# A change to a kernel

A Trainium2 kernel in Tile for eight cores. Each change is traced through the code before it is run; then its result is given, and at the end why.

## The kernel

This version passes the check below.

~~~python
import math
from contextlib import ExitStack
import concourse.bass as bass
import concourse.tile as tile
from concourse import mybir
from concourse.libnrt import (
    PhysicalAddress,
    get_dma_mask_from_physical,
    logical_to_physical_core_id,
)
BF = mybir.dt.bfloat16
F32 = mybir.dt.float32
ALU = mybir.AluOpType
ACT = mybir.ActivationFunctionType
AX = mybir.AxisListType
ET = mybir.EngineType
P = 128
NH = 8
MAGIC = 12582912.0
GROUP = [list(range(8))]
def input_shard_spec():
    pair = ("core_a", "core_b")
    every = ("core_a", "core_b", "hbm")
    spec = {
        "x": (pair, None, None),
        "ctx_2048": (pair, None, None),
        "L0_xattn_o_w": ("hbm", None),
        "L0_ffn_w1": (every, None),
        "L0_ffn_w3": (every, None),
        "L0_ffn_w2": (every, None),
    }
    for n in ("q", "k", "v", "ki", "vi"):
        spec[f"L0_xattn_{n}_w"] = (None, "hbm")
        spec[f"L0_xattn_{n}_b"] = ("hbm",)
    for n in ("nq_s", "nkt_s", "nki_s"):
        spec[f"L0_xattn_{n}"] = ("hbm",)
    return spec
def _target(arm, rank):
    base = arm.logical - arm.logical % 8
    phys = logical_to_physical_core_id(base + rank, arm.node_id_4)
    pa = PhysicalAddress.from_phys(phys, node_id=arm.node_id_4)
    return pa, get_dma_mask_from_physical(int(arm) % 128, phys)
def kernel(tc, ins, outs):
    nc = tc.nc
    with ExitStack() as es:
        _body(tc, nc, ins, outs[0], es)
def _body(tc, nc, ins, out, es):
    x = ins["x"]
    ctx = ins["ctx_2048"]
    W = {n: ins[f"L0_xattn_{n}_w"] for n in ("q", "k", "v", "ki", "vi", "o")}
    w1, w2, w3 = ins["L0_ffn_w1"], ins["L0_ffn_w2"], ins["L0_ffn_w3"]
    hh = nc.sync.partition_id() & 1
    cp = es.enter_context(tc.sbuf_pool(name="const", bufs=1))
    wp = es.enter_context(tc.sbuf_pool(name="work", bufs=2))
    absr = cp.tile([1, 8, 4], F32, name="absr")
    wall = cp.tile([P, 8, 2112], BF, name="wall")
    ssr = cp.tile([P, 8], F32, name="ssr")
    colr = cp.tile([P, 4], F32, name="colr")
    por = [cp.tile([P, 512], F32, name=f"por{i}") for i in range(2)]
    fin = [cp.tile([P, 7, 256], BF, name=f"fin{i}") for i in range(4)]
    es.enter_context(tc.manual_schedule(engines={ET.PE, ET.Activation, ET.DVE, ET.Pool}))
    ones = cp.tile([P, P], BF, name="ones")
    nc.vector.memset(ones[:], 1.0)
    zeros = cp.tile([P, 8], BF, name="zeros")
    nc.vector.memset(zeros[:], 0.0)
    ident = cp.tile([P, P], BF, name="ident")
    nc.gpsimd.memset(ident[:], 0.0)
    nc.gpsimd.affine_select(
        out=ident[:], in_=ident[:], compare_op=ALU.not_equal, fill=1.0,
        base=0, pattern=[[-1, P]], channel_multiplier=1)
    onesf = cp.tile([P, P], F32, name="onesf")
    nc.vector.memset(onesf[:], 1.0)
    epsb = cp.tile([P, 4], F32, name="epsb")
    nc.vector.memset(epsb[:, 0:1], 1e-5)
    nc.vector.memset(epsb[:, 1:2], 2048 * 1e-6)
    nc.vector.memset(epsb[:, 2:3], math.log(2048.0 / math.sqrt(128.0)))
    nc.vector.memset(epsb[:, 3:4], -MAGIC)
    mhalf = cp.tile([P, 1], F32, name="mhalf")
    nc.vector.memset(mhalf[:], -0.5)
    ind = cp.tile([P, 4, 2], BF, name="ind")
    nc.vector.memset(ind[:, 0:2, 0:1], 1.0)
    nc.vector.memset(ind[:, 0:2, 1:2], 0.0)
    nc.vector.memset(ind[:, 2:4, 0:1], 0.0)
    nc.vector.memset(ind[:, 2:4, 1:2], 1.0)
    nc.vector.memset(ind[0:1, 2, 0:1], 1.0)
    nc.vector.memset(ind[0:1, 2, 1:2], 0.0)
    for f in fin[:3]:
        nc.vector.memset(f[:], 0.0)
    nc.scalar.preload_act_table_set("natural_log_exp_and_others")
    vec = cp.tile([64, P], BF, name="vec")
    for i, n in ((2, "ki_b"), (5, "nq_s"), (7, "nki_s"), (1, "k_b"), (6, "nkt_s"),
                 (0, "q_b"), (3, "v_b"), (4, "vi_b")):
        (nc.scalar if i in (2, 5, 7, 1) else nc.gpsimd).dma_start(
            out=vec[8 * i:8 * i + 8, :],
            in_=ins[f"L0_xattn_{n}"].rearrange("(h p) -> h p", p=P))
    cx = cp.tile([P, 4, 512], BF, name="cx", tag="cx")
    for i in range(2):
        nc.sync.dma_start(
            out=cx[:, 2 * i:2 * i + 2, :],
            in_=ctx[0, i * 256:(i + 1) * 256].rearrange("(t p) d -> p t d", p=P))
    wt = {}
    def loadw(n, a, b):
        if n not in wt:
            wt[n] = cp.tile([P, 4, 1024], BF, name=f"w{n}", tag=f"w{n}")
        nc.sync.dma_start(out=wt[n][:, :, a:b], in_=W[n].rearrange("(c p) n -> p c n", p=P)[:, :, a:b])
    xs = cp.tile([P, 4, 512], BF, name="xs")
    for i, off in ((0, hh * 256), (1, 256 - hh * 256)):
        nc.sync.dma_start(
            out=xs[:].rearrange("p (t s) d -> p s t d", s=2)[:, i],
            in_=x[0, bass.ds(off, 256), :].rearrange("(t p) d -> p t d", p=P))
    for a, b in ((0, 256), (256, 512), (512, 1024)):
        loadw("ki", a, b)
        loadw("k", a, b)
    loadw("q", 0, 512)
    loadw("q", 512, 1024)
    n1 = cp.tile([P, 2, 512], BF, name="n1")
    n3 = cp.tile([P, 2, 512], BF, name="n3")
    n2 = cp.tile([64, 1408], BF, name="n2")
    nc.sync.dma_start(out=n1[:, 0, :], in_=w1[0:128, :])
    nc.sync.dma_start(out=n1[0:48, 1, :], in_=w1[128:176, :])
    nc.sync.dma_start(out=n3[:, 0, :], in_=w3[0:128, :])
    nc.sync.dma_start(out=n3[0:48, 1, :], in_=w3[128:176, :])
    nc.sync.dma_start(out=n2[:], in_=w2[:, :])
    for n in ("vi", "v"):
        loadw(n, 0, 512)
        loadw(n, 512, 1024)
    ow = cp.tile([P, NH, 512], BF, name="ow")
    nc.sync.dma_start(out=ow[:], in_=W["o"].rearrange("(h p) n -> p h n", p=P))
    ob = cp.tile([P, 512], BF, name="ob")
    nc.sync.dma_start(out=ob[:], in_=ins["L0_xattn_o_b"][:].partition_broadcast(P))
    kT = cp.tile([P, NH, 512], BF, name="kT", tag="kT")
    qT = cp.tile([P, NH, 512], BF, name="qT")
    aT = cp.tile([P, NH, 512], BF, name="aT")
    sso = cp.tile([P, 8], F32, name="sso")
    cT = cp.tile([P, 4, 512], BF, name="cT", tag="cT")
    xT = cp.tile([P, 4, 512], BF, name="xT", tag="xT")
    vA = cp.tile([P, 3, NH, 129], BF, name="vA")
    vM = cp.tile([P, NH, 258], BF, name="vM")
    mean = cp.tile([P, 4], F32, name="mean")
    mean127 = cp.tile([P, 4], F32, name="mean127")
    wr = cp.tile([P, 2112], BF, name="wr")
    wm = cp.tile([P, 2112], BF, name="wm")
    xb = cp.tile([P, 2, 512], F32, name="xb", tag="xn")
    nc.gpsimd.memset(fin[3][:], 0.0)
    nc.gpsimd.memset(vA[:, :, :, 128:129], 1.0)
    nc.gpsimd.memset(vM[:, :, 0:129], 0.0)
    nc.gpsimd.memset(vM[0:1, :, 128:129], 1.0)
    nc.gpsimd.memset(vM[:, :, 257:258], 1.0)
    nc.gpsimd.memset(vM[0:1, :, 257:258], 0.0)
    cc = es.enter_context(tc.collective(
        replica_groups=GROUP,
        shared_outs=[absr[:], wall[:], ssr[:], colr[:]] + [b[:] for b in por + fin],
        sems=10,
    ))
    s_abs, s_w, s_ss, s_col, s_p0, s_p1, *s_fin = cc.sems
    s_po = (s_p0, s_p1)
    def to_pair(buf_out, buf_in, sem):
        for arm in tc.SwitchCoreId([ET.Pool], n=128):
            pa, mask = _target(arm, (arm.logical % 8) ^ 1)
            cc.remote_dma(
                buf_out, buf_in, remote_sem=sem, pid=pa.pnc,
                routing_id=pa.rid, dma_engine_mask=mask,
            )
    def from_pair(buf_out, sem):
        cc.wait_inc(sem, 16, acquire=[buf_out])
    def to_rank0(i, buf_in):
        for arm in tc.SwitchCoreId([ET.Pool], n=128):
            me = arm.logical % 8
            if me:
                pa, mask = _target(arm, 0)
                cc.remote_dma(fin[i][:, me - 1, :], buf_in, remote_sem=s_fin[i], pid=pa.pnc,
                              routing_id=pa.rid, dma_engine_mask=mask)
            else:
                total = sum(
                    bin(get_dma_mask_from_physical(
                        logical_to_physical_core_id(arm.logical + r, arm.node_id_4),
                        int(arm) % 128)).count("1")
                    for r in range(1, 8))
                cc.wait_inc(s_fin[i], total, acquire=[fin[i][:]])
    def stats(src, dst):
        st = wp.tile([P, 6], F32, name="bst")
        nc.vector.bn_stats(st[:], src)
        nc.vector.bn_aggr(dst, st[:])
    with tc.psum_pool(name="ps1", bufs=1, reuse_waits="tile") as pp:
        def bank(name="mm"):
            return pp.tile([P, 512], F32, name=name, tag="mm", bufs=5)
        def tbank(shape, name):
            return pp.tile(shape, BF, name=name, tag="tp", bufs=2)
        def transpose_tokens(src, dst, t, pt, evac=None):
            for c in range(4):
                nc.tensor.transpose(pt[:, c, :], src[:, t, c * P:(c + 1) * P], ident[:])
            evac = evac or (nc.vector.tensor_copy if t % 2 else nc.scalar.copy)
            evac(dst[:, :, t * P:(t + 1) * P], pt[:])
        warm = pp.tile([P, P], F32, name="warm", tag="ss", bufs=1)
        def keep_warm(n):
            for i in range(n):
                nc.tensor.matmul(warm[:], ones[:], ones[:], start=True, stop=True)
        keep_warm(26)
        for t in range(4):
            transpose_tokens(cx, cT, t, pp.tile([P, 4, P], BF, name="ptc", tag="mm", bufs=5))
        keep_warm(14)
        pv = tbank([P, 64], "pv")
        nc.tensor.transpose(pv[:], vec[:], ident[0:64, 0:64])
        vecT = cp.tile([P, 8, 8], F32, name="vecT")
        nc.vector.tensor_copy(vecT[:].rearrange("p a b -> p (a b)"), pv[:])
        QB, KB, KIB = vecT[:, 0], vecT[:, 1], vecT[:, 2]
        vb = cp.tile([P, 8], F32, name="vb")
        sk = cp.tile([P, 3, 8], F32, name="sk")
        nc.vector.tensor_mul(sk[:, 0], vecT[:, 5], vecT[:, 7])
        nc.vector.tensor_mul(sk[:, 1], vecT[:, 5], vecT[:, 6])
        nc.vector.tensor_mul(sk[:, 2], sk[:, 1], vecT[:, 1])
        nc.vector.tensor_add(vb[:], vecT[:, 3], vecT[:, 4])
        xn = cp.tile([P, 4, 512], BF, name="xn", tag="xn")
        mv1 = cp.tile([P, 4, 2], F32, name="mv1")
        rs1 = cp.tile([P, 4], F32, name="rs1")
        sqs = {}
        pss = pp.tile([P, 8], F32, name="pss", tag="ss", bufs=1)
        nc.tensor.matmul(pss[:], ones[:], zeros[:], start=True, stop=False, skip_group_check=True)
        def proj_k(h):
            ps = bank()
            hs = slice(h * P, (h + 1) * P)
            for c in range(4):
                nc.tensor.matmul(ps[:, 0:257], wt["ki"][:, c, hs], cT[:, c, 0:257],
                                 start=c == 0, stop=c == 3)
            for c in range(4):
                nc.tensor.matmul(ps[:, 257:512], wt["k"][:, c, hs], cT[:, c, 257:512],
                                 start=c == 0, stop=c == 3)
            sq = wp.tile([P, 512], BF, name="sq", bufs=5)
            nc.scalar.activation(sq[:, 0:257], ps[:, 0:257], ACT.Square, bias=KIB[:, h:h + 1])
            nc.scalar.activation(sq[:, 257:512], ps[:, 257:512], ACT.Square, bias=KB[:, h:h + 1])
            if h < 5:
                nc.scalar.activation(kT[:, h, 257:512], ps[:, 257:512], ACT.Identity,
                                     bias=sk[:, 2, h:h + 1], scale=sk[:, 1, h:h + 1])
            if h == 0:
                for t in range(4):
                    stats(xs[:, t, :], mv1[:, t, :])
            nc.vector.tensor_scalar(kT[:, h, 0:257], ps[:, 0:257], KIB[:, h:h + 1],
                                    sk[:, 0, h:h + 1], ALU.add, ALU.mult)
            if h >= 5:
                nc.vector.tensor_scalar(kT[:, h, 257:512], ps[:, 257:512], KB[:, h:h + 1],
                                        sk[:, 1, h:h + 1], ALU.add, ALU.mult)
            sqs[h] = sq
        def proj_q(h):
            ps = bank()
            hs = slice(h * P, (h + 1) * P)
            for c in range(4):
                nc.tensor.matmul(ps[:], wt["q"][:, c, hs], xT[:, c, :], start=c == 0, stop=c == 3)
            sq = wp.tile([P, 512], BF, name="sq", bufs=5)
            nc.scalar.activation(sq[:], ps[:], ACT.Square, bias=QB[:, h:h + 1])
            nc.vector.tensor_scalar(qT[:, h, :], ps[:], QB[:, h:h + 1], None, ALU.add)
            sqs[h] = sq
        def sumsq(h, o):
            for t in range(4):
                nc.tensor.matmul(pss[:, o + t:o + t + 1], sqs[h][:, t * P:(t + 1) * P], ones[:, 0:1],
                                 start=False, stop=h == NH - 1, skip_group_check=True)
        cen = cp.tile([P, 4, 512], BF, name="cen", tag="cx")
        cmb = cp.tile([P, 4, 3], BF, name="cmb")
        def token_means():
            pm = bank("pm")
            for c in range(4):
                for t in range(4):
                    nc.tensor.matmul(pm[:, 2 * c:2 * c + 2], cx[:, t, c * P:(c + 1) * P], ind[:, t, :],
                                     start=t == 0, stop=t == 3)
            pmv = pm[:, 0:8].rearrange("p (c k) -> p c k", k=2)
            nc.vector.tensor_scalar(cmb[:, :, 0], pmv[:, :, 0], 1.0 / 257, None, ALU.mult)
            nc.vector.tensor_scalar(cmb[:, :, 2], pmv[:, :, 1], 1.0 / 255, None, ALU.mult)
        def centre(c):
            for j, (a, b) in enumerate(((0, 257), (257, 512))):
                nc.vector.tensor_scalar(cen[:, c, a:b], cT[:, c, a:b], cmb[:, c, 2 * j:2 * j + 1],
                                        None, ALU.subtract)
        def weight_transpose(k):
            if k < 2:
                src = (n1, n3)[k]
                pt = tbank([P, 4, 176], "ptw")
                for c in range(4):
                    nc.tensor.transpose(pt[:, c, 0:128], src[:, 0, c * P:(c + 1) * P], ident[:])
                    nc.tensor.transpose(pt[:, c, 128:176], src[0:48, 1, c * P:(c + 1) * P], ident[0:48, 0:48])
            else:
                pt = tbank([P, 11, 64], "ptw2")
                for j in range(11):
                    nc.tensor.transpose(pt[:, j, :], n2[:, j * P:(j + 1) * P], ident[0:64, 0:64])
            nc.scalar.activation(wm[:, k * 704:(k + 1) * 704], pt[:].rearrange("p c f -> p (c f)"),
                                 ACT.Abs, accum_out=ab[:, k:k + 1])
            nc.vector.tensor_copy(wr[:, k * 704:(k + 1) * 704], pt[:].rearrange("p c f -> p (c f)"))
        ab = cp.tile([P, 4], F32, name="ab")
        abo = cp.tile([1, 4], F32, name="abo")
        nc.vector.memset(ab[:], 0.0)
        LAG = 3
        for h in range(NH):
            proj_k(h)
            if h >= LAG:
                sumsq(h - LAG, 0)
            if h == 1:
                token_means()
            if h == 1:
                nc.scalar.activation(rs1[:], mv1[:, :, 1], ACT.Ln, bias=epsb[:, 0:1])
                nc.scalar.activation(rs1[:], rs1[:], ACT.Exp, scale=-0.5)
                for t, eng in ((0, nc.vector), (2, nc.gpsimd), (1, nc.vector), (3, nc.gpsimd)):
                    eng.tensor_scalar(
                        xn[:, t, :], xs[:, t, :], mv1[:, t, 0:1], rs1[:, t:t + 1], ALU.subtract, ALU.mult)
            if h >= 4:
                transpose_tokens(xn, xT, h - 4, tbank([P, 4, P], "pt"))
        thr = cp.tile([P, 4], F32, name="thr")
        nthr = cp.tile([P, 4], F32, name="nthr")
        def share_mean():
            pab = bank("pab")
            nc.tensor.matmul(pab[:, 0:4], onesf[:], ab[:], start=True, stop=True)
            nc.vector.tensor_copy(abo[:], pab[0:1, 0:4])
            inc = cc.remote_dma_broadcast_einops(absr[:], abo[:], remote_sem=s_abs, repeat="R p f -> S p R f")
            cc.wait_inc(s_abs, inc, acquire=[absr[:]])
        def thresholds():
            pam = bank("pam")
            nc.tensor.matmul(pam[:, 0:32], onesf[0:1, :], absr[:].rearrange("p r f -> p (r f)"),
                             start=True, stop=True)
            nc.vector.tensor_reduce(mean[:], pam[:, 0:32].rearrange("p (r f) -> p f r", f=4), AX.X, ALU.add)
            nc.vector.tensor_scalar(mean[:], mean[:], 1.0 / (1408 * 512), 1e-5, ALU.mult, ALU.max)
            nc.vector.tensor_scalar(thr[:], mean[:], 0.5 * (1 + 2.0 ** -20), None, ALU.mult)
            nc.vector.tensor_scalar(nthr[:], mean[:], -0.5 * (1 + 2.0 ** -20), None, ALU.mult)
            nc.vector.tensor_scalar(mean127[:], mean[:], 0.5 / 127.0, None, ALU.mult)
        def ternary(k):
            ks = slice(k * 704, (k + 1) * 704)
            nc.scalar.activation(wm[:, ks], wr[:, ks], ACT.Sign, bias=nthr[:, k:k + 1])
            nc.scalar.activation(wr[:, ks], wr[:, ks], ACT.Sign, bias=thr[:, k:k + 1])
            nc.gpsimd.tensor_tensor(wm[:, ks], wm[:, ks], wr[:, ks], ALU.add)
        for h in range(NH):
            proj_q(h)
            if h == 0:
                for k in range(NH - LAG, NH):
                    sumsq(k, 0)
            if h >= LAG:
                sumsq(h - LAG, 4)
            if h in (1, 2, 3):
                weight_transpose(h - 1)
            if h == 6:
                share_mean()
            if 1 <= h < 5:
                centre(h - 1)
            if h == 5:
                nc.vector.tensor_copy(cmb[:, :, 1:2], cen[:, :, 256:257])
                nc.vector.memset(cen[:, :, 256:257], 0.0)
        pc = bank("pc")
        def const_values(n, a, b):
            o = 0 if n == "vi" else 16
            w = b - a
            for h in range(NH):
                hs = slice(h * P, (h + 1) * P)
                for c in range(4):
                    nc.tensor.matmul(pc[:, o + w * h:o + w * h + w], wt[n][:, c, hs], cmb[:, c, a:b],
                                     start=c == 0, stop=c == 3)
        def proj_v(t):
            n = "vi" if t < 2 else "v"
            dst = (vA[:, 0, :, 0:128], vA[:, 1, :, 0:128], vM[:, :, 129:257], vA[:, 2, :, 0:128])[t]
            for hf in range(2):
                ps = bank()
                for c in range(4):
                    nc.tensor.matmul(ps[:], cen[:, c, t * P:(t + 1) * P],
                                     wt[n][:, c, hf * 512:(hf + 1) * 512], start=c == 0, stop=c == 3)
                src = ps[:].rearrange("p (b d) -> p b d", d=P)
                (nc.scalar.copy if hf else nc.vector.tensor_copy)(dst[:, hf * 4:hf * 4 + 4], src)
        sumsq(NH - 3, 4)
        sumsq(NH - 2, 4)
        const_values("vi", 0, 2)
        sumsq(NH - 1, 4)
        own_ss = cp.tile([P, 8], F32, name="own_ss")
        nc.vector.tensor_copy(sso[:, 0:4], pss[:, 0:4])
        nc.vector.tensor_copy(sso[:, 4:8:2], pss[:, 5:8:2])
        nc.vector.tensor_copy(sso[:, 5:8:2], pss[:, 4:8:2])
        to_pair(ssr[:], sso[:], s_ss)
        nc.vector.tensor_copy(own_ss[:], pss[:])
        from_pair(ssr[:], s_ss)
        pcv = pc[:, 0:16].rearrange("p (h k) -> p h k", k=2)
        cv = cp.tile([P, 8], F32, name="cv")
        v256 = cp.tile([P, 8], BF, name="v256")
        nc.vector.tensor_copy(v256[:], pcv[:, :, 1])
        proj_v(0)
        for i in range(2):
            p8 = bank("p8")
            for h in range(4):
                nc.tensor.matmul(p8[0:1, h * P:(h + 1) * P], v256[:, 4 * i + h:4 * i + h + 1], ident[:],
                                 start=True, stop=True)
            nc.scalar.copy(vM[0:1, 4 * i:4 * i + 4, 0:128],
                           p8[0:1, :].rearrange("p (h d) -> p h d", d=P))
        const_values("v", 2, 3)
        rt = cp.tile([P, 8], F32, name="rt")
        rb = cp.tile([P, 2, 512], BF, name="rb")
        dg = cp.tile([P, 8, P], BF, name="dg")
        nc.vector.tensor_add(rt[:], ssr[:], own_ss[:])
        nc.scalar.activation(rt[:], rt[:], ACT.Ln, bias=epsb[:, 1:2])
        nc.scalar.activation(rt[:], rt[:], ACT.Exp, scale=-0.5)
        for t in range(8):
            nc.vector.tensor_scalar(dg[:, t, :], ident[:], rt[:, t:t + 1], None, ALU.mult)
        proj_v(1)
        thresholds()
        for i in range(2):
            pb = bank("pb")
            for t in range(4):
                nc.tensor.matmul(pb[:, t * P:(t + 1) * P], ones[:], dg[:, 4 * i + t, :], start=True, stop=True)
            nc.scalar.copy(rb[:, i, :], pb[:])
        def scale_qk(eng, h):
            eng.tensor_tensor(kT[:, h, :], kT[:, h, :], rb[:, 0, :], ALU.mult)
            eng.tensor_tensor(qT[:, h, :], qT[:, h, :], rb[:, 1, :], ALU.mult)
        for h in range(6, NH):
            scale_qk(nc.gpsimd, h)
        scale_qk(nc.vector, 0)
        ternary(0)
        proj_v(2)
        scale_qk(nc.vector, 1)
        ternary(1)
        proj_v(3)
        ternary(2)
        scale_qk(nc.vector, 2)
        nc.vector.tensor_add(cv[:], vb[:], pcv[:, :, 0])
        nc.vector.tensor_add(cv[:], cv[:], pc[:, 16:24])
        chl = cp.tile([P, 8, 2], BF, name="chl")
        nc.vector.tensor_copy(chl[:, :, 0], cv[:])
        nc.vector.tensor_sub(chl[:, :, 1], cv[:], chl[:, :, 0])
        for h in range(3, 6):
            scale_qk(nc.vector, h)
    escale = 2048.0 / math.sqrt(128.0)
    rec = cp.tile([P, NH, 4, 2], F32, name="rec")
    x2 = cp.tile([P, 2, 512], F32, name="x2", tag="cx")
    poo = cp.tile([P, 2, 512], F32, name="poo", tag="wki")
    xcs = cp.tile([P, 2, 512], F32, name="xcs", tag="xT")
    xqs = cp.tile([P, 2, 2, 512], BF, name="xqs", tag="cT")
    am = cp.tile([P, 2], F32, name="am")
    st4 = cp.tile([P, 2, 4], F32, name="st4")
    sqj = cp.tile([P, 512], BF, name="sqj")
    mx = cp.tile([P, 2], F32, name="mx")
    qsc = cp.tile([P, 2], F32, name="qsc")
    sc = cp.tile([P, 2, 2], F32, name="sc")
    def flip(pt, u, evac=nc.scalar.copy):
        h, half = u % NH, u // NH
        for qc in range(2):
            nc.tensor.transpose(pt[:, qc, :], ohs[u][:, qc, :], ident[:])
        evac(aT[:, h, half * 256:half * 256 + 256], pt[:, 0:2].rearrange("p t q -> p (t q)"))
    def oproj(ps, s, heads=range(NH)):
        for h in heads:
            nc.tensor.matmul(ps, aT[:, h, s * P:(s + 1) * P], ow[:, h, :],
                             start=h == 0, stop=h == NH - 1)
    def send_partial(t, ps):
        nc.scalar.copy(poo[:, t, :], ps)
        to_pair(por[t][:], poo[:, t, :], s_po[t])
        from_pair(por[t][:], s_po[t])
    def chain0():
        xt, xc = x2[:, 0, :], xcs[:, 0, :]
        mv, rs = st4[:, 0, 0:2], st4[:, 0, 3:4]
        a, q = am[:, 0:1], qsc[:, 0:1]
        nc.gpsimd.tensor_tensor(xt, xt, por[0][:], ALU.add)
        yield
        stats(xt, mv)
        nc.gpsimd.tensor_scalar(rs, mv[:, 1:2], 1e-5, None, ALU.add)
        nc.gpsimd.tensor_tensor(rs, rs, mhalf[:], ALU.pow)
        yield
        nc.vector.tensor_scalar(xc, xt, mv[:, 0:1], None, ALU.subtract)
        nc.vector.tensor_reduce(mx[:, 0:1], xc, AX.X, ALU.max, apply_absolute_value=True)
        nc.vector.tensor_scalar(a, mx[:, 0:1], rs, 1e-5, ALU.mult, ALU.max)
        nc.vector.reciprocal(q, a)
        nc.vector.tensor_scalar(q, q, rs, 127.0, ALU.mult, ALU.mult)
        nc.vector.tensor_scalar(xc, xc, q, MAGIC, ALU.mult, ALU.add)
        nc.vector.tensor_scalar(xqs[:, 0, 0, :], xc, MAGIC, None, ALU.subtract)
        nc.vector.tensor_scalar(sc[:, 0, :], mean127[:, 0:2], a, None, ALU.mult)
        yield
    def chain(t):
        xt, xc = x2[:, t, :], xcs[:, t, :]
        sm, nm, ssx, rs = (st4[:, t, i:i + 1] for i in range(4))
        a, q = am[:, t:t + 1], qsc[:, t:t + 1]
        nc.vector.scalar_tensor_tensor(xt, xt, 0.0, por[t][:], ALU.add, ALU.add, accum_out=sm)
        yield
        nc.vector.tensor_scalar(nm, sm, -1.0 / 512, None, ALU.mult)
        nc.vector.tensor_scalar(xc, xt, nm, None, ALU.add)
        nc.scalar.activation(sqj[:], xt, ACT.Square, bias=nm, accum_out=ssx)
        nc.gpsimd.tensor_scalar(rs, ssx, 1.0 / 512, 1e-5, ALU.mult, ALU.add)
        nc.gpsimd.tensor_tensor(rs, rs, mhalf[:], ALU.pow)
        nc.vector.tensor_reduce(mx[:, t:t + 1], xc, AX.X, ALU.max, apply_absolute_value=True)
        yield
        nc.vector.tensor_scalar(a, mx[:, t:t + 1], rs, 1e-5, ALU.mult, ALU.max)
        nc.vector.reciprocal(q, a)
        nc.vector.tensor_scalar(q, q, rs, 127.0, ALU.mult, ALU.mult)
        nc.vector.tensor_scalar(xc, xc, q, MAGIC, ALU.mult, ALU.add)
        nc.vector.tensor_scalar(xqs[:, 0, t, :], xc, MAGIC, None, ALU.subtract)
        nc.vector.tensor_scalar(sc[:, t, :], mean127[:, 0:2], a, None, ALU.mult)
        yield
    PTs, ohs, late = {}, {}, []
    def finish_values():
        if late:
            o, v, r, a = late.pop()
            nc.vector.scalar_tensor_tensor(o, v, r, a, ALU.mult, ALU.add)
    NU = 2 * NH
    with tc.psum_pool(name="ps2", bufs=1, reuse_waits="tile") as pp:
        def scores(u):
            h, half = u % NH, u // NH
            PTs[u] = wp.tile([P, 4, 256], BF, name="PT", bufs=3)
            s2 = pp.tile([P, 4, 256], F32, name="s2", tag="s", bufs=2)
            for kc in range(4):
                nc.tensor.matmul(s2[:, kc, :], kT[:, h, kc * P:(kc + 1) * P],
                                 qT[:, h, half * 256:half * 256 + 256], start=True, stop=True)
            nc.scalar.activation(PTs[u][:], s2[:], ACT.Exp, scale=escale)
        def values(u, qc):
            h, half = u % NH, u // NH
            if qc == 0:
                ohs[u] = wp.tile([P, 2, P], BF, name="oh", bufs=4)
            PT = PTs[u]
            qs = slice(qc * P, (qc + 1) * P)
            av = pp.tile([P, 512], F32, name="av", tag="av", bufs=3)
            mm = lambda o, k, v, **kw: nc.tensor.matmul(o, PT[:, k, qs], v, skip_group_check=True, **kw)
            mm(av[:, 0:258], 2, vM[:, h, :], start=True, stop=False)
            mm(av[:, 0:129], 0, vA[:, 0, h, :], start=False, stop=False)
            mm(av[:, 0:129], 1, vA[:, 1, h, :], start=False, stop=False)
            mm(av[:, 129:258], 3, vA[:, 2, h, :], start=False, stop=True)
            avv = av[:, 0:258].rearrange("p (a b) -> p a b", a=2)
            r = rec[:, h, 2 * half + qc, :]
            nc.vector.reciprocal(r, avv[:, :, 128])
            finish_values()
            tmp = wp.tile([P, P], F32, name="tmp", bufs=3)
            nc.vector.tensor_scalar(tmp[:], avv[:, 0, 0:128], r[:, 0:1], None, ALU.mult)
            late.append((ohs[u][:, qc, :], avv[:, 1, 0:128], r[:, 1:2], tmp[:]))
        def small(name):
            return pp.tile([P, 512], F32, name=name, tag="av", bufs=3)
        col = cp.tile([P, 4], F32, name="col")
        hl = cp.tile([P, 2, 4], BF, name="hl")
        def const_col():
            pr = small("pr")
            for j in range(4):
                for h in range(NH):
                    nc.tensor.matmul(pr[:, 2 * j:2 * j + 2], ow[:, h, j * P:(j + 1) * P], chl[:, h, :],
                                     start=h == 0, stop=h == NH - 1)
            prs = cp.tile([P, 8], F32, name="prs")
            nc.vector.tensor_copy(prs[:], pr[:, 0:8])
            prv = prs[:].rearrange("p (j k) -> p j k", k=2)
            nc.vector.tensor_add(col[:], prv[:, :, 0], prv[:, :, 1])
            to_pair(colr[:], col[:], s_col)
            from_pair(colr[:], s_col)
            return cc.remote_dma_broadcast_einops(wall[:], wm[:], remote_sem=s_w, repeat="R p f -> S p R f")
        def const_row():
            pr2 = small("pr2")
            for j in range(4):
                for k in range(2):
                    nc.tensor.matmul(pr2[:, j * P:(j + 1) * P], hl[:, k, j:j + 1].to_broadcast([P, P]),
                                     ident[:], start=k == 0, stop=k == 1)
            crow = cp.tile([P, 512], F32, name="crow")
            nc.scalar.copy(crow[:], pr2[:])
            nc.gpsimd.tensor_tensor(crow[:], crow[:], ob[:], ALU.add)
            for t in range(2):
                nc.gpsimd.tensor_tensor(xb[:, t, :], xs[:, 2 * t, :], crow[:], ALU.add)
        def const_split():
            nc.vector.tensor_add(col[:], col[:], colr[:])
            nc.vector.tensor_copy(hl[:, 0, :], col[:])
            nc.vector.tensor_sub(hl[:, 1, :], col[:], hl[:, 0, :])
        scores(0)
        ch0 = chain0()
        for u in range(NU):
            if u + 1 < NU:
                scores(u + 1)
            if u + 2 == NU:
                nc.scalar.preload_act_table_set("silu_and_others")
            values(u, 0)
            if u > 1:
                pt = pp.tile([P, 2, P], BF, name="pt", tag="tp", bufs=1)
                flip(pt, u - 2, nc.vector.tensor_copy if u == NU - 1 else nc.scalar.copy)
            values(u, 1)
            if u == 1:
                inc_w = const_col()
            if u == 5:
                const_split()
            if u == 6:
                const_row()
                cc.wait_inc(s_w, inc_w, acquire=[wall[:]])
            if u == NH + 1:
                pA = small("pA")
                oproj(pA[:], 1)
                send_partial(0, pA[:])
            if u == NH + 2:
                pB = small("pB")
                oproj(pB[:], 0)
                nc.vector.tensor_add(x2[:, 0, :], xb[:, 0, :], pB[:])
            if u in (11, 14):
                next(ch0)
        finish_values()
    with tc.psum_pool(name="ps3", bufs=1, reuse_waits="tile") as pp:
        def bank(name="mm"):
            return pp.tile([P, 512], F32, name=name, tag="mm", bufs=6)
        def tbank(shape, name):
            return pp.tile(shape, BF, name=name, tag="tp", bufs=2)
        yos = cp.tile([P, 2, 512], BF, name="yos", tag="kT")
        xqTs = {}
        def transpose_in(t):
            pt = tbank([P, 4, P], "pt")
            for c in range(4):
                nc.tensor.transpose(pt[:, c, :], xqs[:, 0, t, c * P:(c + 1) * P], ident[:])
            xqT = xqs[:, 1, t, :].rearrange("p (c q) -> p c q", q=P)
            nc.scalar.copy(xqT, pt[:])
            xqTs[t] = xqT
        hus, hms, hqs, gs = {}, {}, {}, {}
        def up_mm(t, nb):
            rr = slice(2 * nb, 2 * nb + 2)
            g1, g3 = bank("g1"), bank("g3")
            for g, o in ((g1, 0), (g3, 704)):
                for c in range(4):
                    nc.tensor.matmul(g[:, 0:352], xqTs[t][:, c, :],
                                     wall[:, rr, o + c * 176:o + (c + 1) * 176],
                                     start=c == 0, stop=c == 3)
            if nb == 0:
                hus[t] = cp.tile([P, 1408], F32, name="hu", tag=("wv", "wk")[t])
                hms[t] = wp.tile([P, 4], F32, name="hm")
            gs[t, nb] = g1, g3
        def up_silu(t, nb):
            g1, g3 = gs[t, nb]
            sl = wp.tile([P, 352], F32, name="sl", bufs=3)
            nc.scalar.activation(sl[:], g1[:, 0:352], ACT.Silu, scale=sc[:, t, 0:1])
            gs[t, nb] = sl, g3
        def up_mul(t, nb):
            sl, g3 = gs[t, nb]
            nc.vector.tensor_mul(hus[t][:, nb * 352:(nb + 1) * 352], sl[:], g3[:, 0:352])
        def up_max(t, nb):
            hslice = hus[t][:, nb * 352:(nb + 1) * 352]
            nc.vector.tensor_reduce(hms[t][:, nb:nb + 1], hslice, AX.X, ALU.max, apply_absolute_value=True)
        cos = {}
        def chain_mid(t):
            hu = hus[t]
            ha = wp.tile([P, 1], F32, name="ha")
            hs = wp.tile([P, 1], F32, name="hs")
            co = wp.tile([P, 1], F32, name="co")
            nc.vector.tensor_reduce(ha[:], hms[t][:], AX.X, ALU.max)
            nc.vector.tensor_scalar(ha[:], ha[:], sc[:, t, 1:2], 1e-5, ALU.mult, ALU.max)
            nc.vector.reciprocal(hs[:], ha[:])
            nc.vector.tensor_scalar(hs[:], hs[:], sc[:, t, 1:2], 127.0, ALU.mult, ALU.mult)
            hq = cp.tile([P, 1408], BF, name="hq", tag=("wq", "wvi")[t])
            for i, (a, b) in enumerate(((0, 512), (512, 1024), (1024, 1408))):
                nc.vector.tensor_scalar(hu[:, a:b], hu[:, a:b], hs[:], MAGIC, ALU.mult, ALU.add)
                if t and i != 1:
                    nc.vector.tensor_scalar(hq[:, a:b], hu[:, a:b], MAGIC, None, ALU.subtract)
                elif t:
                    nc.scalar.activation(hq[:, a:b], hu[:, a:b], ACT.Identity, bias=epsb[:, 3:4])
            nc.vector.tensor_mul(co[:], ha[:], mean127[:, 2:3])
            cos[t] = co
            hqs[t] = hq
        def late_round(a, b):
            nc.scalar.activation(hqs[0][:, a:b], hus[0][:, a:b], ACT.Identity, bias=epsb[:, 3:4])
        hqTs = cp.tile([P, 2, 11, P], BF, name="hqTs")
        def transpose_mid(t):
            for a, b in ((0, 4), (4, 8), (8, 11)):
                pt = tbank([P, 4, P], "pth")
                for j in range(a, b):
                    nc.tensor.transpose(pt[:, j - a, :], hqs[t][:, j * P:(j + 1) * P], ident[:])
                nc.scalar.copy(hqTs[:, t, a:b, :], pt[:, 0:b - a, :])
        outv = out[:].flatten_outer_dims().rearrange("(r t p) d -> t p r d", t=2, p=P)
        def down(t, i, a, b):
            py = bank("py")
            for j in range(11):
                nc.tensor.matmul(
                    py[:, 0:b - a], hqTs[:, t, j, :],
                    wall[:, a // 64:b // 64, 1408 + j * 64:1408 + (j + 1) * 64],
                    start=j == 0, stop=j == 10)
            yo = yos[:, t, a:b]
            nc.vector.scalar_tensor_tensor(yo, py[:, 0:b - a], cos[t][:], x2[:, t, a:b], ALU.mult, ALU.add)
            to_rank0(i, yo)
            stores.append((t, i, a, b))
        stores = []
        flip(tbank([P, 4, P], "pt"), NU - 2, nc.vector.tensor_copy)
        pC = bank("pC")
        oproj(pC[:], 3, range(4))
        flip(tbank([P, 4, P], "pt"), NU - 1, nc.vector.tensor_copy)
        next(ch0)
        oproj(pC[:], 3, range(4, NH))
        send_partial(1, pC[:])
        pD = bank("pD")
        oproj(pD[:], 2)
        transpose_in(0)
        nc.vector.tensor_add(x2[:, 1, :], xb[:, 1, :], pD[:])
        ch1 = chain(1)
        next(ch1)
        up_mm(0, 0)
        up_silu(0, 0)
        next(ch1)
        up_mul(0, 0)
        up_mm(0, 1)
        up_silu(0, 1)
        next(ch1)
        up_mul(0, 1)
        up_max(0, 0)
        up_mm(0, 2)
        up_silu(0, 2)
        up_mul(0, 2)
        up_max(0, 1)
        transpose_in(1)
        up_mm(0, 3)
        up_silu(0, 3)
        up_mul(0, 3)
        up_max(0, 2)
        up_max(0, 3)
        chain_mid(0)
        for nb in range(4):
            up_mm(1, nb)
            up_silu(1, nb)
            if nb < 3:
                late_round((0, 512, 1024)[nb], (512, 1024, 1408)[nb])
            up_mul(1, nb)
            if nb:
                up_max(1, nb - 1)
        up_max(1, 3)
        transpose_mid(0)
        chain_mid(1)
        down(0, 0, 0, 256)
        down(0, 1, 256, 512)
        transpose_mid(1)
        down(1, 2, 0, 256)
        down(1, 3, 256, 512)
        for arm in tc.SwitchCoreId([ET.SP], n=128):
            if arm.logical % 8 == 0:
                for t, i, a, b in stores:
                    nc.sync.dma_start(out=outv[t, :, 0, a:b], in_=yos[:, t, a:b])
                    nc.sync.dma_start(out=outv[t, :, 1:8, a:b], in_=fin[i][:])
~~~

## The check

Each version is built for the chip and then run in the instruction-level simulator with its race detector on. The run must end, and the outputs must be finite and agree with the reference within bounds. A version can fail by a data race, a semaphore race, a deadlock, NaN or inf, wrong values, a read of memory that it has not written, or a refusal by the build. The simulator fills memory that was never written with NaN and refuses most reads of bytes that still belong to an earlier tile. Tile gives a tile its slot at its first write; tiles of one tag take their slots in the order in which the code first writes them, while other ready work may be reordered; a deadlock over slots is found when the kernel is built.

## Change 1, to the kernel above

~~~diff
--- before.py
+++ after.py
@@ -17,6 +17,7 @@
 P = 128
 NH = 8
 MAGIC = 12582912.0
+SAFE = 70.0
 GROUP = [list(range(8))]
 def input_shard_spec():
     pair = ("core_a", "core_b")
@@ -61,7 +62,7 @@
     es.enter_context(tc.manual_schedule(engines={ET.PE, ET.Activation, ET.DVE, ET.Pool}))
     ones = cp.tile([P, P], BF, name="ones")
     nc.vector.memset(ones[:], 1.0)
-    zeros = cp.tile([P, 8], BF, name="zeros")
+    zeros = cp.tile([P, 64], BF, name="zeros")
     nc.vector.memset(zeros[:], 0.0)
     ident = cp.tile([P, P], BF, name="ident")
     nc.gpsimd.memset(ident[:], 0.0)
@@ -205,17 +206,20 @@
         nc.vector.tensor_copy(vecT[:].rearrange("p a b -> p (a b)"), pv[:])
         QB, KB, KIB = vecT[:, 0], vecT[:, 1], vecT[:, 2]
         vb = cp.tile([P, 8], F32, name="vb")
+        bnd = cp.tile([P, 3], BF, name="bnd")
         sk = cp.tile([P, 3, 8], F32, name="sk")
         nc.vector.tensor_mul(sk[:, 0], vecT[:, 5], vecT[:, 7])
         nc.vector.tensor_mul(sk[:, 1], vecT[:, 5], vecT[:, 6])
         nc.vector.tensor_mul(sk[:, 2], sk[:, 1], vecT[:, 1])
         nc.vector.tensor_add(vb[:], vecT[:, 3], vecT[:, 4])
+        nc.vector.tensor_reduce(bnd[:, 0:1], sk[:, 0:2].rearrange("p a b -> p (a b)"), AX.X, ALU.max,
+                                apply_absolute_value=True)
         xn = cp.tile([P, 4, 512], BF, name="xn", tag="xn")
         mv1 = cp.tile([P, 4, 2], F32, name="mv1")
         rs1 = cp.tile([P, 4], F32, name="rs1")
         sqs = {}
-        pss = pp.tile([P, 8], F32, name="pss", tag="ss", bufs=1)
-        nc.tensor.matmul(pss[:], ones[:], zeros[:], start=True, stop=False, skip_group_check=True)
+        pss = pp.tile([P, 8, NH], F32, name="pss", tag="ss", bufs=1)
+        nc.tensor.matmul(pss[:].rearrange("p t h -> p (t h)"), ones[:], zeros[:], start=True, stop=False, skip_group_check=True)
         def proj_k(h):
             ps = bank()
             hs = slice(h * P, (h + 1) * P)
@@ -251,7 +255,7 @@
             sqs[h] = sq
         def sumsq(h, o):
             for t in range(4):
-                nc.tensor.matmul(pss[:, o + t:o + t + 1], sqs[h][:, t * P:(t + 1) * P], ones[:, 0:1],
+                nc.tensor.matmul(pss[:, o + t, h:h + 1], sqs[h][:, t * P:(t + 1) * P], ones[:, 0:1],
                                  start=False, stop=h == NH - 1, skip_group_check=True)
         cen = cp.tile([P, 4, 512], BF, name="cen", tag="cx")
         cmb = cp.tile([P, 4, 3], BF, name="cmb")
@@ -362,11 +366,13 @@
         const_values("vi", 0, 2)
         sumsq(NH - 1, 4)
         own_ss = cp.tile([P, 8], F32, name="own_ss")
-        nc.vector.tensor_copy(sso[:, 0:4], pss[:, 0:4])
-        nc.vector.tensor_copy(sso[:, 4:8:2], pss[:, 5:8:2])
-        nc.vector.tensor_copy(sso[:, 5:8:2], pss[:, 4:8:2])
+        hmax = cp.tile([P, 8], F32, name="hmax")
+        nc.vector.tensor_reduce(own_ss[:], pss[:], AX.X, ALU.add)
+        nc.vector.tensor_copy(sso[:, 0:4], own_ss[:, 0:4])
+        nc.vector.tensor_copy(sso[:, 4:8:2], own_ss[:, 5:8:2])
+        nc.vector.tensor_copy(sso[:, 5:8:2], own_ss[:, 4:8:2])
         to_pair(ssr[:], sso[:], s_ss)
-        nc.vector.tensor_copy(own_ss[:], pss[:])
+        nc.vector.tensor_reduce(hmax[:], pss[:], AX.X, ALU.max)
         from_pair(ssr[:], s_ss)
         pcv = pc[:, 0:16].rearrange("p (h k) -> p h k", k=2)
         cv = cp.tile([P, 8], F32, name="cv")
@@ -416,6 +422,9 @@
         nc.vector.tensor_sub(chl[:, :, 1], cv[:], chl[:, :, 0])
         for h in range(3, 6):
             scale_qk(nc.vector, h)
+        nc.vector.tensor_mul(hmax[:], hmax[:], rt[:])
+        nc.vector.tensor_mul(hmax[:], hmax[:], rt[:])
+        nc.vector.tensor_reduce(bnd[:, 1:3], hmax[:].rearrange("p (a b) -> p a b", a=2), AX.X, ALU.max)
     escale = 2048.0 / math.sqrt(128.0)
     rec = cp.tile([P, NH, 4, 2], F32, name="rec")
     x2 = cp.tile([P, 2, 512], F32, name="x2", tag="cx")
@@ -546,6 +555,54 @@
             nc.vector.tensor_add(col[:], col[:], colr[:])
             nc.vector.tensor_copy(hl[:, 0, :], col[:])
             nc.vector.tensor_sub(hl[:, 1, :], col[:], hl[:, 0, :])
+        bm = cp.tile([1, 4], F32, name="bm")
+        safe = cp.tile([1, 1], mybir.dt.int32, name="safe")
+        def bound_rows():
+            pb = small("pbnd")
+            for i in range(3):
+                nc.tensor.matmul(pb[0:1, i * P:(i + 1) * P], bnd[:, i:i + 1], ident[:], start=True, stop=True)
+            nc.vector.tensor_reduce(bm[:, 0:3], pb[0:1, 0:3 * P].rearrange("p (a b) -> p a b", a=3),
+                                    AX.X, ALU.max)
+            nc.vector.tensor_mul(bm[:, 3:4], bm[:, 0:1], bm[:, 0:1])
+            nc.vector.scalar_tensor_tensor(bm[:, 3:4], bm[:, 3:4], bm[:, 1:2], bm[:, 2:3], ALU.mult, ALU.mult)
+            nc.vector.tensor_scalar(safe[:], bm[:, 3:4], (SAFE / escale) ** 2, None, ALU.is_lt)
+        def guarded(half):
+            qm = cp.tile([P, 2], F32, name="qm")
+            qr = cp.tile([P, 2], F32, name="qr")
+            qp = cp.tile([P, 512], BF, name="qp")
+            qt = cp.tile([P, 4, P], BF, name="qt")
+            qo = cp.tile([P, P], F32, name="qo")
+            qb = cp.tile([P, P], BF, name="qb")
+            def head(h):
+                for qc in range(2):
+                    q0 = half * 256 + qc * P
+                    s1 = pp.tile([P, 512], F32, name="s1", tag="av", bufs=3)
+                    nc.tensor.matmul(s1[:], qT[:, h, q0:q0 + P], kT[:, h, :], start=True, stop=True)
+                    for i, (a, b) in enumerate(((0, 257), (257, 512))):
+                        nc.vector.tensor_reduce(qm[:, i:i + 1], s1[:, a:b], AX.X, ALU.max)
+                    nc.vector.tensor_scalar(qm[:], qm[:], -escale, None, ALU.mult)
+                    for i, (a, b) in enumerate(((0, 257), (257, 512))):
+                        nc.scalar.activation(qp[:, a:b], s1[:, a:b], ACT.Exp, scale=escale, bias=qm[:, i:i + 1])
+                    pt = pp.tile([P, 4, P], BF, name="ptg", tag="tp", bufs=1)
+                    for kc in range(4):
+                        nc.tensor.transpose(pt[:, kc, :], qp[:, kc * P:(kc + 1) * P], ident[:])
+                    nc.scalar.copy(qt[:], pt[:])
+                    av = pp.tile([P, 512], F32, name="avg", tag="av", bufs=3)
+                    mm = lambda o, k, v, **kw: nc.tensor.matmul(o, qt[:, k, :], v, skip_group_check=True, **kw)
+                    mm(av[:, 0:258], 2, vM[:, h, :], start=True, stop=False)
+                    mm(av[:, 0:129], 0, vA[:, 0, h, :], start=False, stop=False)
+                    mm(av[:, 0:129], 1, vA[:, 1, h, :], start=False, stop=False)
+                    mm(av[:, 129:258], 3, vA[:, 2, h, :], start=False, stop=True)
+                    avv = av[:, 0:258].rearrange("p (a b) -> p a b", a=2)
+                    nc.vector.reciprocal(qr[:], avv[:, :, 128])
+                    nc.vector.tensor_scalar(qo[:], avv[:, 0, 0:128], qr[:, 0:1], None, ALU.mult)
+                    nc.vector.scalar_tensor_tensor(qb[:], avv[:, 1, 0:128], qr[:, 1:2], qo[:], ALU.mult, ALU.add)
+                    pf = pp.tile([P, 4, P], BF, name="ptf", tag="tp", bufs=1)
+                    nc.tensor.transpose(pf[:, 0, :], qb[:], ident[:])
+                    nc.scalar.copy(aT[:, h, q0:q0 + P], pf[:, 0, :])
+            with tc.If(ok == 0):
+                with tc.For_i(0, NH, 1) as i:
+                    head(i)
         scores(0)
         ch0 = chain0()
         for u in range(NU):
@@ -558,6 +615,11 @@
                 pt = pp.tile([P, 2, P], BF, name="pt", tag="tp", bufs=1)
                 flip(pt, u - 2, nc.vector.tensor_copy if u == NU - 1 else nc.scalar.copy)
             values(u, 1)
+            if u == 2:
+                bound_rows()
+            if u == 5:
+                ok = nc.values_load(safe[:], min_val=0, max_val=1,
+                                    skip_runtime_bounds_check_because="the result of a comparison is 0 or 1")
             if u == 1:
                 inc_w = const_col()
             if u == 5:
@@ -566,6 +628,8 @@
                 const_row()
                 cc.wait_inc(s_w, inc_w, acquire=[wall[:]])
             if u == NH + 1:
+                finish_values()
+                guarded(0)
                 pA = small("pA")
                 oproj(pA[:], 1)
                 send_partial(0, pA[:])
@@ -576,6 +640,9 @@
             if u in (11, 14):
                 next(ch0)
         finish_values()
+        for u in (NU - 2, NU - 1):
+            flip(pp.tile([P, 4, P], BF, name="pt", tag="tp", bufs=1), u, nc.vector.tensor_copy)
+        guarded(1)
     with tc.psum_pool(name="ps3", bufs=1, reuse_waits="tile") as pp:
         def bank(name="mm"):
             return pp.tile([P, 512], F32, name=name, tag="mm", bufs=6)
@@ -656,10 +723,8 @@
             to_rank0(i, yo)
             stores.append((t, i, a, b))
         stores = []
-        flip(tbank([P, 4, P], "pt"), NU - 2, nc.vector.tensor_copy)
         pC = bank("pC")
         oproj(pC[:], 3, range(4))
-        flip(tbank([P, 4, P], "pt"), NU - 1, nc.vector.tensor_copy)
         next(ch0)
         oproj(pC[:], 3, range(4, NH))
         send_partial(1, pC[:])
~~~

### Trace

1. Hunks in order.
 - `SAFE = 70.0`. `zeros` grows to [128,64].
 - New `bnd` [128,3] BF; column 0 is filled from `sk`.
 - `pss` becomes [128,8,8] F32 (256 bytes, tag "ss"); the opening matmul covers 64 columns.
 - `sumsq` writes column (o+t, h).
 - `own_ss` and `hmax` are reduced from `pss`; `sso` is copied from `own_ss`.
 - `hmax` is scaled by `rt` twice and reduced into `bnd[:, 1:3]`.
 - New `bm`, `safe`, `bound_rows`, `guarded`, with SBUF tiles qm, qr, qp, qt, qo, qb and PSUM tags "av" and "tp".
 - Calls: `bound_rows` at u=2, `values_load` at u=5, `guarded(0)` at u=9, `guarded(1)` after the loop. The last two flips move from ps3 into ps2.

2. `pss` accumulation. The opening matmul multiplies by zeros with start=True over all 64 columns, so every column's bit is set and its data is 0. Later matmuls with start=False add. First trip: `sumsq(0, 0)` at h=3 writes columns (0..3, 0). Last: `sumsq(7, 4)` writes (4..7, 7). All eight h come for each half: K heads 0..4 in the first loop, 5..7 at proj_q(0); Q heads 0..4 in the second loop, 5..7 after it. No other matmul uses that bank after the opening one, since `warm` precedes `pss` in the tag.

3. Can columns h<7 be read when stop=True now reaches only h=7? The Trainium skill's PSUM page says last_mm behaves as flag 0. `values` also leaves columns 0:129 with stop=False, which are then read under `skip_group_check=True`. The flag decides no value here.

4. Exchange. `tensor_reduce(own_ss[:], pss[:], AX.X, ALU.add)` maps [128,8,8] to [128,8] in fp32. `sso[:, 4:8:2]` takes own columns 5,7 and `sso[:, 5:8:2]` takes 4,6, the same swap as before. `own_ss` now precedes `to_pair` and is still ahead of `rt`. Sent bytes and `s_ss` are unchanged.

5. Bound arithmetic. `hmax` is own head energy in own token order, and `rt` is in the same order, since the partner's `sso` arrives swapped. After two multiplications it is a fraction of total energy. Columns 0..3 are K and 4..7 are Q, which matches `"p (a b) -> p a b", a=2`. `bm[3]` is w² · k · q, compared with (70/181.02)² = 0.1495. That is the square of escale·w·|k||q| < 70, consistent with `sk` being applied once, on K. With energy spread over 16 heads, k and q are near 1/16 to 0.1, giving about 0.01·w². The flag should be 1 unless w nears 4. Unshifted exp stays finite below 70, so the original path remains right.

6. Operand rules in `bound_rows`. `bnd` and `ident` are both BF, and the output is fp32 in partition 0, three 128-column pieces (1536 bytes, one bank). Each start=True clears bits but keeps data, and nothing accumulates afterwards. `bm` is a one-partition reduce from PSUM. `safe` is int32 in SBUF receiving 0 or 1. Writers: `bnd[:,0:1]` by the early reduce, `bnd[:,1:3]` at the end of ps1, all on DVE before u=2. Does a BF reduce output trip a low-precision check? Both are ALU.max, which selects and does not accumulate; the check's code is not printed.

7. PSUM slots. ps2 holds "s" 2×4096 bytes = 4 banks, "av" 3, "tp" 1: 8 banks. `pbnd` at u=2 is the third av tile after values(2,0) and values(2,1); it needs the slot of values(1,1), whose late read was done by `finish_values` inside values(2,0). At u=9 `finish_values()` empties `late` before s1, so all three av slots can drain. Each qc then uses s1, avg, each fully read before the trip ends. ptg is read by `copy(qt)` before ptf is first written, as tp has one slot. No cycle.

8. Does `guarded(0)` race with ordinary flips on `aT`? At u=9 `flip(pt, 7)` has been traced before `values(9, 1)`, so half 0 is complete, and the guard writes columns 0:256 only. `oproj(pA, 1)` is traced afterwards and takes tokens 128:256. Tile tracks these overlaps. For half 1 the flips of 14 and 15 now come after the final `finish_values()`, so `ohs[15]` is complete, and both precede `guarded(1)`. pC in ps3 reads later.

9. `oh` has four slots: u=15 reuses that of u=11, flipped at u=13. The moved flips free nothing that ps2 waits for. The third `next(ch0)` stays where it was and reads x2, st4 and mean127.

10. Names and layout in `guarded`. `ok` is assigned at u=5, ahead of u=9. `pp` is still ps2 at both calls. s1 is [query, key] with maxima over 0:257 and 257:512; four transposes return [key, query] chunks. Chunk 2 goes with vM, 0 and 1 with vA 0 and 1, 3 with vA 2, as in `values`. Key 256 is row 0 of chunk 2, with its value in vM[0, 0:129]. Separate shifts per group cancel in separate denominators.

11. Activation tables: `silu_and_others` is preloaded at u=14, yet `guarded(1)` contains Exp. The skill's ScalarE page says a missing function gives garbage silently, but also that a back-end pass puts a load before each activation that needs one. Moreover, by step 5 the body is expected to be skipped.

12. SBUF total, rounded to 32 bytes. The const pool without new tiles: shared buffers 52416; constants and vec 1504; cx 4096; five weights 40960; xs 4096; n1, n2, n3 6912; ow and ob 9216; kT, qT, aT 24576; cT and xT 8192; vA 6208, vM 4128; wr and wm 8448; xn 4096; rb, dg, crow, sqj 7168; hqTs 5632; rec 256; remaining small tiles about 1120. That is 189024, with zeros at 128. Work pool: 64+5120+6144+2048+1536+4224+256 = 19392. Sum 208416. New: qp 1024, qt 1024, qo 512, qb 256, six small at 32 = 3008. Total 211424 against about 208 KiB: about 1,400 bytes spare, thin but inside.

13. Control flow. `tc.If` is a discrete unit and `For_i` drains at its back edge; dynamic h moves only the free dimension of kT, qT, vM, vA, aT, never partitions. Both are traced identically on every core and contain no remote traffic, so divergent flags could not break a pairing. How a conditional combines with manual scheduling is not printed.

14. Weighing. No certain fault follows from the printed lines. Riskiest new access is the conditional write of `aT` in `guarded`, closed by the flips and `finish_values()` preceding each call. Residual risk lies in a builder refusal: the loop under manual scheduling, or the thin SBUF margin. The forecast is a pass.

Verdict before the run: it passes the check (chance of passing: 66 in 100).

### Result

The version passed the check.

## Why change 1 passed

A near version deadlocked:

~~~text
concourse.bass_interp.DeadlockException: Deadlock detected!
Tile s1_1520 (needed by I-1507, BassTileConditionalBlock from kernel.py::603) is waiting for a slot of tag 'av' of pool 'ps2' (bufs=3); only 1 of that tag's slots is held (by av_1492), but this control-flow block can't start until as many are free as its body uses.
If the tiles on a line above must be live at the same time, raise bufs= for their tag or give some of them another tag.
Core 0, ins I-1569, InstMatmult from kernel.py::447 deadlocked waiting for instruction I-1543, InstTensorCopy from kernel.py::602 to complete in instruction I-1569
[cut]
~~~

From that version to this one:

~~~diff
--- before.py
+++ after.py
@@ -629,4 +629,5 @@
                 cc.wait_inc(s_w, inc_w, acquire=[wall[:]])
             if u == NH + 1:
+                finish_values()
                 guarded(0)
                 pA = small("pA")
~~~

The easiest place to break is the entry to `guarded(0)` at `u == NH + 1`. Before it, `values(9, 1)` has run. Its `av` has had its first half read into `tmp`, but the read of `avv[:, 1, 0:128]` is deferred in `late` and would be issued only by the next `values` call, after the conditional block. That tile therefore still holds one of the three "av" slots.

The message states the rule: a control-flow block "can't start until as many are free as its body uses". It adds that only one slot is held, by an `av` tile. The body writes `s1` and `avg` for each `qc`, four "av" tiles per head with `bufs=3`. With one slot held and two free it still could not start, so it needs all three. With one held by a tile whose last reader comes after the block, the block waits on that reader, and work behind the block waits in turn.

The added `finish_values()` issues the deferred read before the block, so the slot is released. It also completes `ohs[9]`. `guarded(1)` has the same protection: the loop's closing `finish_values()` precedes it, as do the moved flips, whose "tp" slot is released after their copies. The only differing line between the two versions is that call.

On a chip. No chip run of this version is shown, and a pass in the simulator leaves that open.

The trace in hindsight. The forecast was right. Step 7 decided it: "`finish_values()` empties `late` before s1, so all three av slots can drain" names the exact line whose absence deadlocked the near version, though without the rule that a block needs its slots free at entry. Step 8's order for `guarded(1)` holds.

Step 7 leaves out that `const_col` writes `pr` on the same tag at u=1, after `values(1, 1)`. The third "av" tile before `pbnd` is therefore `pr`, which the copy into `prs` reads inside `const_col`. The conclusion is unchanged.

Step 5's 16 heads are right: each core projects `NH = 8`, and `rt` is taken from `ssr` plus `own_ss`, the total of both cores of the pair. Its conclusion, that the guarded body is likely skipped, rests on inputs that are not printed, so the pass does not show whether that body ran.

Step 13 left conditionals under manual scheduling open, and step 12 the thin SBUF sum; the pass settles that the build accepts both. Step 6's unprinted low-precision check is settled likewise.

To carry over. When a conditional or loop block that allocates pool tiles is placed inside a software-pipelined loop, check for each tag that its body uses that as many slots can be free as the body uses: where it needs all of them and the reading engine is under manual scheduling, every tile of that tag first written before the block and not used in its body must have its last reader issued before it, deferred reads included.
